# A change to a kernel

A Trainium2 kernel in raw Bass. Each change is traced through the code before it is run; then its result is given, and at the end why.

## The inputs

From the reference program:

~~~python
kernel_name = 'mk_sandwich_d1_jaxref_r8_52352d'
_drawn_inputs = setup_inputs
def setup_inputs(seed: int=0):
    np.random.seed(seed)
    _w = jnp.asarray
    def _L0_attn_setup():
        import jax, jax.numpy as jnp
        import numpy as np
        import math
        B, T, E = (2, 256, 256)
        G, QPG, D = (4, 4, 128)
        def sinusoidal_pe(t, d, dtype):
            pos = jnp.arange(t, dtype=jnp.float32)[:, None]
            i = jnp.arange(0, d, 2, dtype=jnp.float32)
            inv_freq = jnp.exp(-(jnp.log(10000.0) * i / d))
            ang = pos * inv_freq
            pe = jnp.zeros((t, d), dtype=jnp.float32)
            pe = pe.at[:, 0::2].set(jnp.sin(ang)).at[:, 1::2].set(jnp.cos(ang))
            return pe.astype(dtype)
        key = jax.random.key(seed)
        ks = jax.random.split(key, 6)
        s = lambda fan_in: 1.0 / math.sqrt(fan_in)
        return {'x': jax.random.normal(ks[0], (B, T, E), dtype=jnp.float32), 'wq': jax.random.uniform(ks[1], (E, G * QPG * D), jnp.float32, -s(E), s(E)), 'bq': jax.random.uniform(ks[2], (G * QPG * D,), jnp.float32, -s(E), s(E)), 'wkv': jax.random.uniform(ks[3], (E, 2 * G * D), jnp.float32, -s(E), s(E)), 'bkv': jax.random.uniform(ks[4], (2 * G * D,), jnp.float32, -s(E), s(E)), 'wo': jax.random.uniform(ks[5], (G * QPG * D, E), jnp.float32, -s(G * QPG * D), s(G * QPG * D))}
    _L0_attn_in = _L0_attn_setup()
    def _L0_ffn_setup():
        import jax, jax.numpy as jnp
        import numpy as np
        H = 256
        F = 176
        E = 64
        TOP_K = 6
        CAP = 64
        SCALE = 1.0
        F_SH = 2 * F
        B, S = (1, 256)
        key = jax.random.key(seed)
        ks = jax.random.split(key, 8)
        s = 0.02
        return {'hidden_states': jax.random.normal(ks[0], (B, S, H), jnp.float32), 'gate_w': jax.random.normal(ks[1], (E, H), jnp.float32) * s, 'w_gate': jax.random.normal(ks[2], (E, H, F), jnp.float32) * s, 'w_up': jax.random.normal(ks[3], (E, H, F), jnp.float32) * s, 'w_down': jax.random.normal(ks[4], (E, F, H), jnp.float32) * s, 'sh_gate': jax.random.normal(ks[5], (F_SH, H), jnp.float32) * s, 'sh_up': jax.random.normal(ks[6], (F_SH, H), jnp.float32) * s, 'sh_down': jax.random.normal(ks[7], (H, F_SH), jnp.float32) * s}
    _L0_ffn_in = _L0_ffn_setup()
    _d = {'L0_attn_x': _L0_attn_in['x'], 'L0_attn_wq': _L0_attn_in['wq'], 'L0_attn_bq': _L0_attn_in['bq'], 'L0_attn_wkv': _L0_attn_in['wkv'], 'L0_attn_bkv': _L0_attn_in['bkv'], 'L0_attn_wo': _L0_attn_in['wo'], 'L0_ffn_gate_w': _L0_ffn_in['gate_w'], 'L0_ffn_w_gate': _L0_ffn_in['w_gate'], 'L0_ffn_w_up': _L0_ffn_in['w_up'], 'L0_ffn_w_down': _L0_ffn_in['w_down'], 'L0_ffn_sh_gate': _L0_ffn_in['sh_gate'], 'L0_ffn_sh_up': _L0_ffn_in['sh_up'], 'L0_ffn_sh_down': _L0_ffn_in['sh_down']}
    _x0 = _d['L0_attn_x']
    _d['L0_attn_x'] = jax.random.normal(jax.random.fold_in(jax.random.key(seed), 1), (8, 512, 256), dtype=_x0.dtype)
    del _x0
    return _d
def setup_inputs(seed=0):
    import zlib
    import numpy as np
    out = dict(_drawn_inputs(seed))
    spreads = {}
    factors = {'L0_attn_bq': 2.822,
     'L0_ffn_gate_w': 3.506,
     'L0_ffn_w_gate': 2.861,
     'L0_ffn_w_up': 2.748,
     'L0_ffn_w_down': 2.758}
    for name, (base, spread) in spreads.items():
        noise = np.random.default_rng([zlib.crc32(name.encode()), seed]).standard_normal(out[name].shape)
        drawn = base * np.exp(spread * noise) if base else spread * noise
        out[name] = jnp.asarray(drawn.astype(out[name].dtype))
    for name, factor in factors.items():
        out[name] = (out[name] * factor).astype(out[name].dtype)
    return out
~~~

## The kernel

This version passes the check below. Parts that the changes do not touch are left out, as marked.

~~~python
from contextlib import ExitStack
import concourse.bass as bass
from concourse import mybir
F32 = mybir.dt.float32
F32R = mybir.dt.float32r
BF16 = mybir.dt.bfloat16
I32 = mybir.dt.int32
U32 = mybir.dt.uint32
ALU = mybir.AluOpType
ACT = mybir.ActivationFunctionType
AX = mybir.AxisListType.X
P = 128
TOP_K = 6
CAP = 64
EPS = 1e-5
MAGIC = 0x5F3759DF
BIG = 3.0e38
MASKED = -1.0e30
# ... lines 19 to 32 stand in the diff
    NF = len(FCH)
# ... lines 34 to 40 stand in the diff
    NP = NE // 2
    LAST = NB - 1
    assert T == 512 and E == 256 and F % 2 == 0 and NE == 64 and NQ == 16 and NG == 4 and NF == 3
    table = nc.dram_tensor("token_table", [NT + 1, ROW], F32, kind="Internal").ap()
    x2_dram = nc.dram_tensor("x2_rows", [NT, E], F32, kind="Internal").ap()
    sums = nc.dram_tensor("ffn_sums", [2 * SUMROWS, E], F32, kind="Internal").ap()
# ... lines 47 to 55 stand in the diff
        at = [0]
        base = nc.sbuf_usable_end - nc.sbuf_bytes_remaining
        at[0] = (base + 31) // 32 * 32
        def place(name, shape, dt):
            size = 4 if dt in (F32, F32R, I32, U32) else 2
            for n in shape[1:]:
                size *= n
            t = nc.alloc_sbuf_tensor_at(name, shape, dt, offset=at[0])
            at[0] += (size + 31) // 32 * 32
            return t
        weights_at = at[0]
        wq_h, wq_l = (place(f"wq_{s}", [P, EC, NQ * P], F32R) for s in "hl")
        wkv_h, wkv_l = (place(f"wkv_{s}", [P, EC, 2 * NG * P], F32R) for s in "hl")
        wkv_end = at[0]
        wo_h, wo_l = (place(f"wo_{s}", [P, NQ, E], F32R) for s in "hl")
        weights_end = at[0]
        sg_h, sg_l = (place(f"sg_{s}", [P, EC, FS], F32R) for s in "hl")
        su_h, su_l = (place(f"su_{s}", [P, EC, FS], F32R) for s in "hl")
        sd_h, sd_l = (place(f"sd_{s}", [P, NF, E], F32R) for s in "hl")
        gw = place("gw", [P, EC, 2, NE], F32R)
# ... lines 76 to 82 stand in the diff
        work_at = at[0]
        xn_h, xn_l = (place(f"xn_{s}", [P, EC, T], F32R) for s in "hl")
        k_h, k_l = (place(f"k_{s}", [P, NG, T], F32R) for s in "hl")
        v_h, v_l = (place(f"v_{s}", [P, TT, NG * P], F32R) for s in "hl")
        heads_at = at[0]
        q_sum = place("q_sum", [P, T], F32)
        q_h, q_l = (place(f"q_{s}", [P, 2, T], F32R) for s in "hl")
# ... lines 90 to 96 left out
        heads_end = at[0]
        xio = place("xio", [P, TT, E], F32)
        stage_at = at[0]
# ... lines 100 to 107 left out
        logit = place("logit", [P, 2, NE + 2], F32)
        top8 = place("top8", [P, 2, 8], F32)
        left = place("left", [P, 2, NE + 2], F32)
        mask = place("mask", [P, TT, NE], F32)
        soft = place("router_soft", [P, 3, TT], F32)
        rmax, psum_, pinv = (soft[:, k, :] for k in range(3))
        keys = place("keys", [P, CAP + T], F32)
        first = place("first", [P, CAP], F32)
# ... lines 116 to 118 left out
        zero_f = keys[:, CAP:CAP + ROW]
        end_at = at[0]
        assert end_at <= nc.sbuf_usable_end, (end_at, nc.sbuf_usable_end)
        at[0] = stage_at
        STG = 2048
# ... lines 124 to 148 stand in the diff
        x2b_h, x2b_l = (place(f"x2b_{s}", [P, EC, HT], F32R) for s in "hl")
        ab_h, ab_l = (place(f"ab_{s}", [P, NF, HT], F32R) for s in "hl")
# ... lines 151 to 167 stand in the diff
        lanes = [(x2_h, x2_l, a_h, a_l, sig, gated), (x2b_h, x2b_l, ab_h, ab_l, sig_b, gated_b)]
        def plain(ap):
            return ap.bitcast(F32)
        dma_const, dma_zero, dma_x = sem("dma_const"), sem("dma_zero"), sem("dma_x")
        dma_stage = [sem(f"dma_stage{i}") for i in range(3)]
        dma_x2, dma_rows, dma_x2in = sem("dma_x2"), sem("dma_rows"), sem("dma_x2in")
# ... lines 174 to 180 stand in the diff
        split_high, split_low = sem("split_high"), sem("split_low")
        exp_made, row_inv, prob_made = (sem(n) for n in ("exp_made", "row_inv", "prob_made"))
        pt_high, values_in = (sem(n) for n in ("pt_high", "values_in"))
        o_high, o_low, out_in, y0_out, y1_out = (
            sem(n) for n in ("o_high", "o_low", "out_in", "y0_out", "y1_out"))
        pos_high, pos_low = sem("pos_high"), sem("pos_low")
        xn_high, v_high, x2_high = sem("xn_high"), sem("v_high"), sem("x2_high")
        var_made, inv_made = sem("var_made"), sem("inv_made")
        x_normed, y_normed, x2_made, x2_normed = (
            sem(n) for n in ("x_normed", "y_normed", "x2_made", "x2_normed"))
        top_made, mask_made, router_exp, weights_made = (
            sem(n) for n in ("top_made", "mask_made", "router_exp", "weights_made"))
        tanh_made, gate_made, a_high, a_low = ([sem(f"{n}{k}") for k in range(2)]
                                               for n in ("tanh_made", "gate_made", "a_high", "a_low"))
        slots_made, slots_turned, index_made = sem("slots_made"), sem("slots_turned"), sem("index_made")
# ... lines 196 to 201 stand in the diff
        ring = [Chan(bank[n], sem(f"{n}_full"), sem(f"{n}_taken")) for n in RING]
        BESIDE = {
            (0, 0): ("v", 0, 0), (0, 1): ("v", 0, 1), (2, 1): ("yt", 0), (2, 2): ("yt", 1), (3, 1): ("k", 1),
            (4, 2): ("v", 1, 0), (5, 2): ("x2t", 0), (6, 0): ("rt", 0), (6, 1): ("v", 1, 1), (6, 2): ("k", 2),
            (7, 0): ("mt", 0), (7, 2): ("gu", 0, 0), (8, 1): ("gu", 0, 1), (8, 2): ("gu", 0, 2), (9, 0): ("sd", 0),
# ... lines 207 to 286 left out
        for c in range(EC):
            src = stage[c][:, 0:2 * NG * P].rearrange("p (g two d) -> p g two d", two=2, d=P)
# ... lines 289 to 312 left out
        parts.append((8, stage[2][0:rn, 0:E], sd_h[0:rn, whole, :], sd_l[0:rn, whole, :], 1.0))
# ... lines 314 to 317 left out
        ZERO_PER = 2048 // E * P
        NZ = 16 * (-(-(2 * SUMROWS - NT) // ZERO_PER) + 1)
        def sync_program(sp):
            def load_piece(n):
                if n >= 3:
                    sp.wait_ge(split_low, piece_end[n - 3])
                sources, rowsn, _ = pieces[n]
                for src, a, w in sources:
                    dst = stage[n % 3][0:rowsn, a:a + w]
                    if len(src.shape) == 3:
                        dst = dst.rearrange("p (c f) -> p c f", c=src.shape[1])
# ... lines 329 to 339 stand in the diff
            zero_left, per, n0 = 2 * SUMROWS - NT, ZERO_PER, NT
            while zero_left:
                m = min(per, zero_left)
                if m >= P:
                    m = m // P * P
                    sp.dma_start(sums[n0:n0 + m, :].rearrange("(p r) e -> p r e", p=P),
                                 zero_f[:, 0:E].rearrange("p (o e) -> p o e", o=1).to_broadcast([P, m // P, E])
                                 ).then_inc(dma_zero, 16)
                else:
                    sp.dma_start(sums[n0:n0 + m, :], zero_f[0:m, 0:E]).then_inc(dma_zero, 16)
                n0 += m
                zero_left -= m
            sp.dma_start(table[NT:NT + 1, :], zero_f[0:1, 0:ROW]).then_inc(dma_zero, 16)
            for n in range(6, len(pieces)):
                load_piece(n)
            def store_x2(b):
                sp.wait_ge(x2_made, b + 1)
                sp.dma_start(x2_rows[b], xio[:]).then_inc(dma_x2, 16)
# ... lines 358 to 364 stand in the diff
                sp.dma_start(table_rows[b], rows[:]).then_inc(dma_rows, 16)
            for b in range(NB):
                if b:
                    _, full, _, u = use("tx", b, 1)
# ... lines 369 to 373 left out
                if b < LAST:
                    if b:
                        sp.wait_ge(dma_x2, 16 * b)
                        sp.wait_ge(x2_normed, b)
                    else:
                        _, full, _, u = use("tx", 0, 1)
                        sp.wait_ge(full, u + 1)
# ... lines 381 to 440 stand in the diff
                return pe.matmul(o, l, r, start=start, stop=stop, skip_group_check=True)
            def mm3(o, l, r, start):
                mm(o, l[0], r[0], start=start)
                mm(o, l[0], r[1])
                return mm(o, l[1], r[0], stop=True)
            def turn_x(b, c):
# ... lines 447 to 450 left out
                for i in range(TT):
                    last = pe.transpose(bk[:, i * P:(i + 1) * P], xio[:, i, c * P:(c + 1) * P], ident[:])
                last.then_inc(full, 1)
            def project(bk, hi, lo, col):
                for c in range(EC):
# ... lines 456 to 463 left out
            def make_q(n):
# ... lines 465 to 467 left out
                if n % NQ == 0 and n:
                    for c in range(EC):
                        _, _, split_, u = use("tx", n // NQ, c)
# ... lines 471 to 514 left out
            def values(n, j):
                b, h = divmod(n, NQ)
                g = h // QPG
                _, _, low, u = use("t", n, j)
                pe.wait_ge(low, u + 1)
                if j == V_ORDER[0] and h % (2 * QPG) == 0:
                    _, _, taken, u = use("v", b, g // 2, 1)
                    pe.wait_ge(taken, u + 1)
                    _, _, taken, u = use("v", b, g // 2, 0)
# ... lines 524 to 558 left out
            def route(b, k):
# ... lines 560 to 562 left out
                _, _, split_, u = use("x2t", b, k)
                pe.wait_ge(split_, u + 1)
                for i in range(2):
                    o_ = bk[:, 2 * i * NE:2 * (i + 1) * NE]
# ... lines 567 to 606 left out
            for c in range(EC):
                _, _, taken, u = use("tx", 0, c)
# ... lines 609 to 647 left out
            turn_y(LAST, 0)
            turn_y(LAST, 1)
            for step in (turn_x2, route, turn_mask):
                for k in range(2):
                    step(LAST, k)
            gates = [(k, n) for n in range(NF) for k in range(2)]
            for k, n in gates[:EARLY]:
# ... lines 655 to 661 stand in the diff
                shared_down(LAST, k)
            def expert_turn(j):
# ... lines 664 to 669 stand in the diff
                    last = pe.transpose(bk[:, c * P:(c + 1) * P], src[:, :, c], ident[:])
                last.then_inc(x_turned, 1)
            def expert_in(j):
                r, bk = j % 2, bank[f"s{j % 2}"]
# ... lines 674 to 685 stand in the diff
                if j > 1:
                    pe.wait_ge(atr_made, j - 1)
                pe.wait_ge(act_made, j + 1)
                src = ag[r][:].rearrange("p (m c) -> p m c", c=2)
                for c in range(2):
                    last = pe.transpose(bk[0:F2, c * P:(c + 1) * P], src[:, :, c], ident[:])
                last.then_inc(act_turned, 1)
            def expert_out(j):
                r, bk = j % 2, bank[f"t{j % 2}"]
                if j > 1:
# ... lines 696 to 716 stand in the diff
                act.wait_ge(dma_stage[piece % 3], piece_in(piece))
                act.activation(hi, src, ACT.Copy, scale=scale).then_inc(split_high, 1)
            def xn_split(b, c):
                bk, full, _, u = use("tx", b, c)
                act.wait_ge(full, u + 1)
                act.activation(xn_h[:, c, :], bk[:], ACT.Copy).then_inc(xn_high, 1)
            def position(h_, step):
                _, _, taken, u = use(*step)
                act.wait_ge(taken, u + 1)
                act.activation(h_, q_sum[:], ACT.Copy).then_inc(pos_high, 1)
# ... lines 727 to 730 left out
            def make_v(b, half, s2):
                bk, full, _, u = use("v", b, half, s2)
                ng = NG // 2
                act.wait_ge(full, u + 1)
                act.activation(v_h[:, 2 * s2:2 * s2 + 2, half * ng * P:(half + 1) * ng * P],
                               bk[:].rearrange("p (s n) -> p s n", s=2), ACT.Copy).then_inc(v_high, 1)
            def exponentials(n, i):
                r = n % 2
                _, _, taken, u = use("s", n, i)
# ... lines 740 to 743 left out
            def turned_high(n, j):
                bk, full, _, u = use("t", n, j)
# ... lines 746 to 755 left out
            def y_out(b):
# ... lines 757 to 760 left out
                act.activation(ytr[:, 0, :], bank["y0"][:], ACT.Copy).then_inc(y0_out, 1)
# ... lines 762 to 768 left out
            def turn_x2(b, k):
                bk, full, _, u = use("x2t", b, k)
# ... lines 771 to 780 left out
            def gate_tanh_(b, k, n):
                bk, full, _, u = use("gu", b, k, n)
# ... lines 783 to 786 left out
            def gate_high(b, k, n):
                _, _, taken, u = use("gu", b, k, n)
# ... lines 789 to 795 left out
            def shared_down(b, k):
                bk, full, taken, u = use("sd", b, k)
                act.wait_ge(full, u + 1)
                act.activation(ytr[:, k, :].rearrange("p (i e) -> p i e", i=2),
                               bk[:].rearrange("p (i e) -> p i e", i=2), ACT.Copy).then_inc(taken, 1)
# ... lines 801 to 859 left out
            for n in range(NF):
                for k in range(2):
                    gate_up(LAST, k, n)
            for k in range(2):
                shared_down(LAST, k)
            def expert_turn(j):
                act.wait_ge(x_turned, j + 1)
                act.activation(xt[j % 2][:, :, :].rearrange("p c n -> p (c n)"), bank[f"y{j % 2}"][:, 0:EC * P],
                               ACT.Copy).then_inc(xt_made, 1)
            def expert_act(j):
                act.wait_ge(gate_in, j + 1)
                act.activation(ex[j % 2][:], bank[f"s{j % 2}"][:, 0:F], ACT.Tanh, scale=0.5).then_inc(gate_tanh, 1)
            def activations_turn(j):
                act.wait_ge(act_turned, j + 1)
                act.activation(atr[j % 2][0:F2, :, :].rearrange("p c n -> p (c n)"), bank["of"[j % 2]][0:F2, 0:2 * P],
# ... lines 875 to 893 stand in the diff
                for k in range(TT):
                    last = act.activation(fa[b][:, k, :], fa[b][:, k, :], ACT.Identity,
                                          scale=nw_[:, 1, k0 + k:k0 + k + 1], bias=nw_[:, 3, k0 + k:k0 + k + 1])
                last.then_inc(final_normed, 1)
        def vector_program(dve):
            steps = [0]
            def done(instruction):
                steps[0] += 1
                instruction.then_inc(vec_step, 1)
                dve.wait_ge(vec_step, steps[0])
            def split(n):
                _, src, hi, lo, scale = parts[n]
                dve.wait_ge(split_high, n + 1)
                dve.scalar_tensor_tensor(out=lo, in0=src, scalar=scale, in1=plain(hi), op0=ALU.mult, op1=ALU.subtract
# ... lines 908 to 938 left out
            def var_y(b):
                for k in range(2):
                    _, _, taken, u = use("yt", b, k)
# ... lines 942 to 956 left out
            def xn_split(b, c):
                bk, _, taken, _ = use("tx", b, c)
                dve.wait_ge(xn_high, 2 * b + c + 1)
                dve.tensor_tensor(xn_l[:, c, :], bk[:], plain(xn_h[:, c, :]), ALU.subtract).then_inc(taken, 1)
# ... lines 961 to 972 left out
            def make_v(b, half, s2):
                bk, _, taken, _ = use("v", b, half, s2)
# ... lines 975 to 990 left out
            def turned_low(n, j):
                h_, l_ = (q[:, inv[j]:inv[j + 1]] for q in (pt_h, pt_l))
                bk, _, taken, _ = use("t", n, j)
                dve.wait_ge(pt_high, 4 * n + TT - j)
                dve.tensor_tensor(l_, bk[:, 0:(TT - j) * P], plain(h_), ALU.subtract).then_inc(taken, 1)
            def output_low(n):
                g = n % NQ // QPG
                dve.wait_ge(o_high, n + 1)
                dve.scalar_tensor_tensor(out=o_l[:], in0=bank["o"][:], scalar=bkv_s[:, 2 * g + 1:2 * g + 2],
                                         in1=plain(o_h[:]), op0=ALU.add, op1=ALU.subtract).then_inc(o_low, 1)
            def y_out(b):
# ... lines 1002 to 1005 left out
                dve.tensor_copy(ytr[:, 1, :], bank["y1"][:]).then_inc(y1_out, 1)
            def turn_x2(b, k):
                bk, _, taken, _ = use("x2t", b, k)
# ... lines 1009 to 1012 left out
            def route(b, k):
# ... lines 1014 to 1021 left out
                dve.tensor_tensor(logit[:, :, 0:NE], halves[:, :, 0, :], left[:, :, 0:NE], ALU.add).then_inc(taken, 1)
# ... lines 1023 to 1031 left out
                dve.tensor_scalar(mask[:, k2, :], left[:, :, 0:NE], -BIG, None, ALU.is_equal).then_inc(mask_made, 1)
            def turn_mask(b, k):
# ... lines 1034 to 1038 left out
                dve.scalar_tensor_tensor(out=keys[0:NE, CAP + k * HT:CAP + (k + 1) * HT], in0=key_row[0:NE, :],
                                         scalar=float(NT - b * T - k * HT), in1=bk[0:NE, 0:HT],
                                         op0=ALU.add, op1=ALU.mult).then_inc(taken, 1)
                dve.wait_ge(router_exp, 2 * b + k + 1)
                done(dve.reciprocal(pinv[:, k2], psum_[:, k2]))
                for i in range(2):
                    o_ = rows[:, 2 * k + i, E:ROW]
                    last = dve.tensor_scalar(o_, o_, pinv[:, 2 * k + i:2 * k + i + 1], None, ALU.mult)
                last.then_inc(weights_made, 1)
            def pick(b, r):
                if r == 0:
                    for k in range(2):
                        _, _, taken, u = use("mt", b, k)
                        dve.wait_ge(taken, u + 1)
                o_, span = first[0:NE, 8 * r:8 * r + 8], keys[0:NE, :]
# ... lines 1054 to 1058 left out
            def gate_silu(b, k, n):
                bk, _, _, _ = use("gu", b, k, n)
# ... lines 1061 to 1065 left out
            def gate_up(b, k, n):
                bk, _, taken, _ = use("gu", b, k, n)
# ... lines 1068 to 1072 left out
                dve.scalar_tensor_tensor(out=lanes[lane][5][0:fn, :], in0=lanes[lane][4][0:fn, :], scalar=0.5,
                                         in1=bk[0:fn, HT:2 * HT], op0=ALU.mult, op1=ALU.mult).then_inc(taken, 1)
# ... lines 1075 to 1102 left out
            dve.tensor_scalar(bq_s[:], bq_s[:], S4, None, ALU.mult).then_inc(consts_made, 1)
# ... lines 1104 to 1160 left out
            var_y(LAST)
            norm_y(LAST)
            var_x2(LAST)
            norm_x2(LAST)
            for step in (turn_x2, route, turn_mask):
                for k in range(2):
                    step(LAST, k)
# ... lines 1168 to 1192 stand in the diff
                x_ = ex[r][:]
                dve.wait_ge(dma_g[j % NX], 16 * (j // NX + 1))
                for u in range(2):
                    q = slice(u * CAP, (u + 1) * CAP)
                    e = E + 2 * j + u
                    last = dve.tensor_scalar(half_w[r][q, :], xg[j % NX][q, e:e + 1], 0.5, None, ALU.mult)
                last.then_inc(half_made, 1)
                dve.wait_ge(half_made, j + 1)
                dve.wait_ge(gate_tanh, j + 1)
                done(dve.scalar_tensor_tensor(out=x_, in0=x_, scalar=1.0, in1=gate, op0=ALU.add, op1=ALU.mult))
                if j > 1:
                    dve.wait_ge(act_turned, j - 1)
# ... lines 1205 to 1214 stand in the diff
                if b == 0:
                    dve.wait_ge(dma_x2in, 16 * NB)
                dve.tensor_tensor(fa[b][:], fa[b][:], fx[b][:], ALU.add).then_inc(final_made, 1)
            add_sums(0)
            add_sums(1)
            for p in range(NB // 2):
                for b in (2 * p + 2, 2 * p + 3):
                    if b < NB:
                        add_sums(b)
                dve.wait_ge(sum_pool, 2 * p + 2)
                dve.wait_ge(sum_dve, 2 * p + 2)
                if p > 1:
                    dve.wait_ge(final_normed, 2 * p - 2)
                variance([fa[b][:, k, :] for b in (2 * p, 2 * p + 1) for k in range(TT)],
# ... lines 1229 to 1234 left out
        def gpsimd_program(pool):
            steps, variances = [0], [0]
            def done(instruction):
                steps[0] += 1
                instruction.then_inc(pool_step, 1)
                pool.wait_ge(pool_step, steps[0])
# ... lines 1241 to 1269 left out
            def add_x(b):
                pool.wait_ge(dma_x, 16 * x_again(b))
                pool.wait_ge(y_normed, b + 1)
                pool.tensor_tensor(xio[:], xio[:], rows[:, :, 0:E], ALU.add).then_inc(x2_made, 1)
            def gate_low(b, k, n):
                lane, fn = lane_of(b, k), FCH[n][1]
                pool.wait_ge(a_high[lane], NF * nth(b, k) + n + 1)
                _, _, ah, al, _, ac = lanes[lane]
# ... lines 1278 to 1319 left out
            add_x(LAST)
            for r in range(3):
                newton(nw, TT, r)
            pool.wait_ge(index_made, 1)
            pool.wait_ge(dma_rows, 16 * NB)
            pool.wait_ge(dma_zero, NZ)
            def gather(j):
                if j >= NX:
                    pool.wait_ge(half_made, j - NX + 1)
                pool.indirect_dma_start(
# ... lines 1330 to 1344 stand in the diff
                for k in range(2):
                    gate_low(LAST, k, n)
            for j in range(NP):
                if j + NX - 1 < NP:
                    gather(j + NX - 1)
# ... lines 1350 to 1356 stand in the diff
            for p in range(NB // 2):
                for b in (2 * p + 2, 2 * p + 3):
                    if b < NB:
                        add_sums(b)
# ... lines 1361 to 1366 left out
                done(pool.tensor_tensor(nwt[:, 3, :], fmv[p % 2][:, :, 0:1].rearrange("p i o -> p (i o)"),
                                        nwt[:, 1, :], ALU.mult))
                pool.tensor_scalar(nwt[:, 3, :], nwt[:, 3, :], -1.0, None, ALU.mult).then_inc(bias_made, 1)
        block = ctx.enter_context(nc.Block())
        @block.sync
        def _(e):
            sync_program(e)
        @block.gpsimd
        def _(e):
            gpsimd_program(e)
        @block.scalar
        def _(e):
            scalar_program(e)
        @block.vector
        def _(e):
            vector_program(e)
        @block.tensor
        def _(e):
            tensor_program(e)
def shape_constants(T, d, NT, cap):
    import numpy as np
    half = T // 2
    pos = np.arange(T, dtype=np.float32)[:, None]
    i = np.arange(0, d, 2, dtype=np.float32)
    inv_freq = np.exp(-(np.log(np.float32(10000.0)) * i / np.float32(d))).astype(np.float32)
    ang = (pos * inv_freq).astype(np.float32)
    pe = np.zeros((T, d), np.float32)
    pe[:, 0::2], pe[:, 1::2] = np.sin(ang), np.cos(ang)
# ... lines 1395 to 1403 stand in the diff
    from concourse.bass_utils import run_bass_kernel_spmd
    a = {k: np.asarray(v) for k, v in inputs.items()}
    x = a["L0_attn_x"]
    B, T, E = x.shape
    nq = a["L0_attn_wq"].shape[1] // P
    arrays = {
        "x": x,
        "wq": a["L0_attn_wq"],
        "bqT": a["L0_attn_bq"].reshape(nq, P).T,
        "wkv": a["L0_attn_wkv"],
# ... lines 1414 to 1422 stand in the diff
        "consts": shape_constants(T, P, B * T, CAP),
    }
    arrays = {k: np.ascontiguousarray(v) for k, v in arrays.items()}
    nc = bacc.Bacc("TRN2", target_bir_lowering=False, num_devices=1)
    args = [nc.dram_tensor(f"in_{k}", v.shape, mybir.dt.from_np(v.dtype), kind="ExternalInput").ap()
            for k, v in arrays.items()]
    out = nc.dram_tensor("out_0", x.shape, F32, kind="ExternalOutput").ap()
    build(nc, *args, out)
    r = run_bass_kernel_spmd(nc, [{f"in_{k}": v for k, v in arrays.items()}], core_ids=[0])
    return r.results[0]["out_0"]
~~~

## The check

Each version is built for the chip and then run in the instruction-level simulator with its race detector on. The run must end, and the outputs must be finite and agree with the reference within bounds. A version can fail by a data race, a semaphore race, a deadlock, NaN or inf, wrong values, a read of memory that it has not written, or a refusal by the build. The simulator fills memory that was never written with NaN and refuses most reads of bytes that still belong to an earlier tile.

## Change 1, to the kernel above

~~~diff
--- before.py
+++ after.py
@@ -19,14 +19,14 @@
 class Chan:
     def __init__(self, bank, full, taken):
         self.bank, self.full, self.taken = bank, full, taken
-def build(nc, x, wq, bqT, wkv, bkvT, wo, gwT, w_gate, w_up, w_down, sgT, suT, sdT, consts, out):
+def build(nc, x, wq, bqT, wkv, bkvT, wo, gwT, w_in, w_out, sgT, suT, sdT, consts, out):
     NB, T, E = x.shape
     NQ = wq.shape[1] // P
     NG = wkv.shape[1] // (2 * P)
     QPG = NQ // NG
     TT = T // P
     EC = E // P
-    NE, _, F = w_gate.shape
+    NE, F = 2 * w_in.shape[0], w_in.shape[4] // 2
     FS = sgT.shape[1]
     NT = NB * T
     FCH = [(f, min(P, FS - f)) for f in range(0, FS, P)]
@@ -34,7 +34,7 @@
     HT = T // 2
     F2 = F // 2
     ROW = E + NE
-    TRASH = CAP
+    TRASH = 2 * CAP
     SUMROWS = NT + TRASH
     S4 = float(P) ** -0.25
     N = NB * NQ
@@ -47,9 +47,11 @@
     x_rows = x.rearrange("b (i p) e -> b p i e", p=P)
     x2_rows = x2_dram.rearrange("(b i p) e -> b p i e", p=P, i=TT)
     table_rows = table[0:NT, :].rearrange("(b i p) e -> b p i e", p=P, i=TT)
-    sum_rows = [sums[a * SUMROWS:a * SUMROWS + NT, :].rearrange("(b i p) e -> b p i e", p=P, i=TT)
+    ffn_rows = sums[0:NT, :].rearrange("(b i p) e -> b p i e", p=P, i=TT)
+    x2_runs = x2_dram.rearrange("(b p i) e -> b p i e", p=P, i=TT)
+    sum_runs = [sums[a * SUMROWS:a * SUMROWS + NT, :].rearrange("(b p i) e -> b p i e", p=P, i=TT)
                 for a in range(2)]
-    out_rows = out.rearrange("b (i p) e -> b p i e", p=P)
+    out_runs = out.rearrange("b (p i) e -> b p i e", p=P)
     with ExitStack() as ctx:
         def sem(name):
             return ctx.enter_context(nc.semaphore(name))
@@ -76,7 +78,7 @@
         ident = place("ident", [P, P], F32)
         pe_t = place("pe_t", [P, T], F32)
         key_row = place("key_row", [P, HT], F32)
-        slot_row = place("slot_row", [P, CAP], F32)
+        copy_at = place("copy_at", [P, 2], F32)
         causal = place("causal", [P, T], F32)
         bq_s = place("bq_s", [P, NQ], F32)
         bkv_s = place("bkv_s", [P, 2 * NG], F32)
@@ -124,25 +126,32 @@
         stage = [place(f"stage{i}", [P, STG], F32) for i in range(3)]
         assert at[0] <= stage_end
         at[0] = weights_at
-        NW = 16
+        NW, NWA = 12, 8
         w_gu, w_dn, w_where = [], [], []
         for s in range(NW):
-            w_gu.append(place(f"w_gu{s}", [P, 2, 2 * F], F32))
-            w_dn.append(place(f"w_dn{s}", [P, 2, E], F32))
+            if s == NWA:
+                assert at[0] <= weights_end
+                at[0] = work_at
+            w_gu.append(place(f"w_gu{s}", [P, 2, EC, 2 * F], F32))
+            w_dn.append(place(f"w_dn{s}", [P, 2, 2, E], F32))
             w_where.append(at[0])
-        assert at[0] <= weights_end
+        atr = [place(f"atr{i}", [P, 2, P], F32) for i in range(2)]
+        assert at[0] <= heads_at
+        at[0] = stage_at
+        NX, ND = 8, 4
+        dsum = [place(f"dsum{i}", [P, E], F32) for i in range(ND)]
         at[0] = heads_at
-        NX, ND = 5, 3
         xg = [place(f"xg{i}", [P, ROW], F32) for i in range(NX)]
         xt = [place(f"xt{i}", [P, EC, P], F32) for i in range(2)]
         ex = [place(f"ex{i}", [P, F], F32) for i in range(2)]
         half_w = [place(f"half_w{i}", [P, 1], F32) for i in range(2)]
         ag = [place(f"ag{i}", [P, F], F32) for i in range(2)]
-        atr = [place(f"atr{i}", [P, 2, P], F32) for i in range(2)]
-        dsum = [place(f"dsum{i}", [P, E], F32) for i in range(ND)]
         tok2 = place("tok2", [P, 2 * CAP], F32)
         sct2 = place("sct2", [P, 2 * CAP], F32)
-        empty = place("empty", [P, CAP], F32)
+        aside2 = place("aside2", [P, 2 * CAP], F32)
+        second = place("second", [P, 3, NP], F32)
+        same = [place(f"same{i}", [P, CAP], F32) for i in range(2)]
+        twice = [place(f"twice{i}", [P, 1], F32) for i in range(2)]
         idx_g = place("idx_g", [P, NP], I32)
         idx_s = place("idx_s", [P, NP], I32)
         after_experts = at[0]
@@ -151,17 +160,18 @@
         sig_b = place("sig_b", [P, HT], F32)
         gated_b = place("act_b", [P, HT], F32)
         assert at[0] <= heads_end, (at[0], heads_end)
-        at[0] = after_experts
-        NFB = 4
+        at[0] = heads_at
         fa = [place(f"fa{b}", [P, TT, E], F32) for b in range(NB)]
         fstat = [place(f"fstat{i}", [P, 2 * TT, 6], F32) for i in range(2)]
         fmv = [place(f"fmv{i}", [P, 2 * TT, 2], F32) for i in range(2)]
         fnw = [place(f"fnw{i}", [P, 4, 2 * TT], F32) for i in range(2)]
-        fb = [place(f"fb{i}", [P, TT, E], F32) for i in range(2)]
         assert at[0] <= end_at, (at[0], end_at)
+        at[0] = weights_at
+        fb = [place(f"fb{b}", [P, TT, E], F32) for b in range(NB)]
+        assert at[0] <= weights_end
         at[0] = work_at
-        fb += [place(f"fb{i}", [P, TT, E], F32) for i in range(2, NFB)]
         fx = [place(f"fx{b}", [P, TT, E], F32) for b in range(NB)]
+        assert at[0] <= heads_at
         RING = ("s0", "t0", "s1", "t1", "f")
         bank = {n: ctx.enter_context(nc.psum_tensor(f"bank_{n}", [P, 512], F32))
                 for n in ("s0", "s1", "t0", "t1", "o", "y0", "y1", "f")}
@@ -174,7 +184,7 @@
         dma_ffn = [sem(f"dma_ffn{k}") for k in range(2)]
         dma_w = [sem(f"dma_w{s}") for s in range(NW)]
         dma_g = [sem(f"dma_g{i}") for i in range(NX)]
-        dma_s, dma_out = sem("dma_s"), sem("dma_out")
+        dma_s, dma_out = [sem(f"dma_s{i}") for i in range(2)], sem("dma_out")
         dma_f = [sem(f"dma_f{b}") for b in range(NB)]
         zero_made = sem("zero_made")
         consts_made = sem("consts_made")
@@ -196,6 +206,8 @@
         x_turned, xt_made, gate_in, gate_tanh, half_made, act_made, act_turned, atr_made, down_in, d_made = (
             sem(f"e_{n}") for n in ("x_turned", "xt_made", "gate_in", "gate_tanh", "half_made", "act_made",
                                     "act_turned", "atr_made", "down_in", "d_made"))
+        same_made, target_made, second_made, same_in = (
+            sem(f"e_{n}") for n in ("same_made", "target_made", "second_made", "same_in"))
         sum_pool, sum_dve, bias_made, final_normed, final_made = (
             sem(n) for n in ("sum_pool", "sum_dve", "bias_made", "final_normed", "final_made"))
         vec_step, pool_step = sem("vec_step"), sem("pool_step")
@@ -329,11 +341,12 @@
                     sp.dma_start(dst, src).then_inc(dma_stage[n % 3], 16)
             sp.dma_start(xio[:], x_rows[0]).then_inc(dma_x, 16)
             c0 = 0
-            for t, n in ((ident, P), (pe_t, T), (key_row, HT), (slot_row, CAP), (causal[:, T - P:T], P)):
+            for t, n in ((ident, P), (pe_t, T), (key_row, HT), (causal[:, T - P:T], P)):
                 sp.dma_start(t[:, 0:n], consts[:, c0:c0 + n]).then_inc(dma_const, 16)
                 c0 += n
             sp.dma_start(bq_s[:], bqT).then_inc(dma_const, 16)
             sp.dma_start(bkv_s[:], bkvT).then_inc(dma_const, 16)
+            sp.dma_start(copy_at[:], consts[:, c0:c0 + 2]).then_inc(dma_const, 16)
             for n in range(6):
                 load_piece(n)
             sp.wait_ge(zero_made, 1)
@@ -358,7 +371,7 @@
             def store_ffn(b, k):
                 _, _, taken, u = use("sd", b, k)
                 sp.wait_ge(taken, u + 1)
-                sp.dma_start(sum_rows[0][b, :, 2 * k:2 * k + 2, :],
+                sp.dma_start(ffn_rows[b, :, 2 * k:2 * k + 2, :],
                              ytr[:, k, :].rearrange("p (i e) -> p i e", i=2)).then_inc(dma_ffn[k], 16)
             def store_rows(b):
                 sp.wait_ge(weights_made, 2 * b + 2)
@@ -381,60 +394,47 @@
                     sp.dma_start(xio[:], x_rows[b + 1]).then_inc(dma_x, 16)
                 if b:
                     store_ffn(b - 1, 1)
-            def load_expert(e):
-                s = e % NW
-                if e >= NW:
-                    sp.wait_ge(down_in, (e - NW) // 2 + 1)
-                for k, w in enumerate((w_gate, w_up)):
-                    sp.dma_start(w_gu[s][:, :, k * F:(k + 1) * F],
-                                 w[e].rearrange("(p c) f -> p c f", c=2)).then_inc(dma_w[s], 16)
-                sp.dma_start(w_dn[s][0:F2, :, :],
-                             w_down[e].rearrange("(p c) h -> p c h", c=2)).then_inc(dma_w[s], 16)
+            def load_pair(j):
+                s = j % NW
+                if j >= NW:
+                    sp.wait_ge(down_in, j - NW + 1)
+                sp.dma_start(w_gu[s][:], w_in[j]).then_inc(dma_w[s], 16)
+                sp.dma_start(w_dn[s][0:F2], w_out[j]).then_inc(dma_w[s], 16)
             sp.wait_ge(dma_x2, 16 * LAST)
             sp.wait_ge(x2_normed, LAST)
             sp.dma_start(xio[:], x_rows[LAST]).then_inc(dma_x, 16)
             _, full, _, u = use("q", N - 1)
             sp.wait_ge(full, u + 1)
-            for e in range(NW):
-                if w_where[e] > wkv_end:
+            for j in range(NWA):
+                if w_where[j] > wkv_end:
                     sp.wait_ge(out_in, N)
-                load_expert(e)
+                load_pair(j)
             sp.wait_ge(out_in, N)
             sp.wait_ge(values_in, 4 * N)
-            for b in range(LAST):
-                sp.dma_start(fx[b][:], x2_rows[b]).then_inc(dma_x2in, 16)
+            for j in range(NWA, NW):
+                load_pair(j)
             store_x2(LAST)
             store_rows(LAST)
             store_ffn(LAST, 0)
             store_ffn(LAST, 1)
-            for j in range(NP):
-                for u in range(2):
-                    if 2 * j + u + NW < NE:
-                        load_expert(2 * j + u + NW)
-                if j == 1:
-                    sp.wait_ge(dma_x2, 16 * NB)
-                    sp.dma_start(fx[LAST][:], x2_rows[LAST]).then_inc(dma_x2in, 16)
+            for j in range(NW, NP):
+                load_pair(j)
+            sp.wait_ge(dma_x2, 16 * NB)
+            sp.wait_ge(down_in, NP // NW * NW)
+            for b in range(NB):
+                sp.dma_start(fx[b][:], x2_runs[b]).then_inc(dma_x2in, 16)
             def load_sums(b):
-                if b >= NFB:
-                    sp.wait_ge(sum_pool, b - NFB + 1)
-                    sp.wait_ge(sum_dve, b - NFB + 1)
-                sp.dma_start(fa[b][:], sum_rows[0][b]).then_inc(dma_f[b], 16)
-                sp.dma_start(fb[b % NFB][:], sum_rows[1][b]).then_inc(dma_f[b], 16)
+                sp.dma_start(fa[b][:], sum_runs[0][b]).then_inc(dma_f[b], 16)
+                sp.dma_start(fb[b][:], sum_runs[1][b]).then_inc(dma_f[b], 16)
             def store_out(b):
                 sp.wait_ge(final_made, b + 1)
-                sp.dma_start(out_rows[b], fa[b][:]).then_inc(dma_out, 16)
-            sp.wait_ge(dma_s, 16 * NP)
-            for b in range(NFB):
+                sp.dma_start(out_runs[b], fa[b][:]).then_inc(dma_out, 16)
+            for i in range(2):
+                sp.wait_ge(dma_s[i], 16 * (NP // 2))
+            for b in range(NB):
                 load_sums(b)
-            for p in range(NB // 2):
-                for b in (2 * p + NFB, 2 * p + 1 + NFB):
-                    if b < NB:
-                        load_sums(b)
-                if p:
-                    store_out(2 * p - 2)
-                    store_out(2 * p - 1)
-            store_out(NB - 2)
-            store_out(NB - 1)
+            for b in range(NB):
+                store_out(b)
             sp.wait_ge(dma_out, 16 * NB)
         def tensor_program(pe):
             def mm(o, l, r, start=False, stop=False):
@@ -655,7 +655,8 @@
                 gate_up(LAST, k, n)
             pe.wait_ge(slots_made, 1)
             pe.transpose(bank["o"][:, 0:NE], tok2[0:NE, :], ident[0:NE, 0:NE])
-            pe.transpose(bank["o"][:, NE:2 * NE], sct2[0:NE, :], ident[0:NE, 0:NE]).then_inc(slots_turned, 1)
+            pe.transpose(bank["o"][:, NE:2 * NE], sct2[0:NE, :], ident[0:NE, 0:NE])
+            pe.transpose(bank["o"][:, 2 * NE:3 * NE], aside2[0:NE, :], ident[0:NE, 0:NE]).then_inc(slots_turned, 1)
             for k, n in gates[EARLY:]:
                 gate_up(LAST, k, n)
             for k in range(2):
@@ -664,6 +665,9 @@
                 bk = bank[f"y{j % 2}"]
                 if j > 1:
                     pe.wait_ge(xt_made, j - 1)
+                    pe.wait_ge(same_made, j - 1)
+                mm(bk[CAP:2 * CAP, EC * P:EC * P + CAP], ident[0:NE, 2 * j:2 * j + 1].to_broadcast([NE, CAP]),
+                   tok2[0:NE, 0:CAP], start=True, stop=True)
                 pe.wait_ge(dma_g[j % NX], 16 * (j // NX + 1))
                 src = xg[j % NX][:, 0:E].rearrange("p (m c) -> p m c", c=EC)
                 for c in range(EC):
@@ -674,12 +678,11 @@
                 if j > 1:
                     pe.wait_ge(act_made, j - 1)
                 pe.wait_ge(xt_made, j + 1)
+                pe.wait_ge(dma_w[j % NW], 32 * (j // NW + 1))
                 for u in range(2):
-                    e = 2 * j + u
-                    pe.wait_ge(dma_w[e % NW], 48 * (e // NW + 1))
                     for c in range(EC):
                         last = mm(bk[u * CAP:(u + 1) * CAP, 0:2 * F], xt[r][:, c, u * CAP:(u + 1) * CAP],
-                                  w_gu[e % NW][:, c, :], start=c == 0, stop=c == EC - 1)
+                                  w_gu[j % NW][:, u, c, :], start=c == 0, stop=c == EC - 1)
                 last.then_inc(gate_in, 1)
             def activations_turn(j):
                 r, bk = j % 2, bank["of"[j % 2]]
@@ -696,21 +699,28 @@
                     pe.wait_ge(d_made, j - 1)
                 pe.wait_ge(atr_made, j + 1)
                 for u in range(2):
-                    e = 2 * j + u
                     for c in range(2):
                         last = mm(bk[u * CAP:(u + 1) * CAP, 0:E], atr[r][0:F2, c, u * CAP:(u + 1) * CAP],
-                                  w_dn[e % NW][0:F2, c, :], start=c == 0, stop=c == 1)
+                                  w_dn[j % NW][0:F2, u, c, :], start=c == 0, stop=c == 1)
                 last.then_inc(down_in, 1)
+            def add_second(j):
+                pe.wait_ge(target_made, j + 1)
+                pe.wait_ge(second_made, j + 1)
+                mm(bank[f"t{j % 2}"][0:CAP, 0:E], same[j % 2][CAP:2 * CAP, :], dsum[j % ND][CAP:2 * CAP, :], stop=True
+                   ).then_inc(same_in, 1)
             expert_turn(0)
             expert_turn(1)
             expert_in(0)
             for j in range(NP):
                 if j + 2 < NP:
                     expert_turn(j + 2)
+                if j:
+                    add_second(j - 1)
                 activations_turn(j)
                 if j + 1 < NP:
                     expert_in(j + 1)
                 expert_out(j)
+            add_second(NP - 1)
         def scalar_program(act):
             def split(n):
                 piece, src, hi, _, scale = parts[n]
@@ -875,19 +885,26 @@
                                ACT.Copy).then_inc(atr_made, 1)
             def expert_out(j):
                 if j >= ND:
-                    act.wait_ge(dma_s, 16 * (j - ND + 1))
+                    act.wait_ge(dma_s[j % 2], 16 * ((j - ND) // 2 + 1))
                 act.wait_ge(down_in, j + 1)
-                act.activation(dsum[j % ND][:], bank[f"t{j % 2}"][:, 0:E], ACT.Copy).then_inc(d_made, 1)
+                act.activation(dsum[j % ND][CAP:2 * CAP, :], bank[f"t{j % 2}"][CAP:2 * CAP, 0:E], ACT.Copy
+                               ).then_inc(second_made, 1)
+            def first_out(j):
+                act.wait_ge(same_in, j + 1)
+                act.activation(dsum[j % ND][0:CAP, :], bank[f"t{j % 2}"][0:CAP, 0:E], ACT.Copy).then_inc(d_made, 1)
             expert_turn(0)
             expert_turn(1)
             expert_act(0)
             for j in range(NP):
                 if j + 2 < NP:
                     expert_turn(j + 2)
+                if j:
+                    first_out(j - 1)
                 activations_turn(j)
                 if j + 1 < NP:
                     expert_act(j + 1)
                 expert_out(j)
+            first_out(NP - 1)
             for b in range(NB):
                 nw_, k0 = fnw[b // 2 % 2], b % 2 * TT
                 act.wait_ge(bias_made, b // 2 + 1)
@@ -1168,25 +1185,42 @@
             for r in range(CAP // 8):
                 pick(LAST, r)
             key = keys[0:NE, 0:CAP]
+            slot = key_row[0:NE, 0:2 * CAP]
             for u in range(2):
-                last = dve.tensor_scalar(tok2[0:NE, u * CAP:(u + 1) * CAP], key, -1.0, float(NT), ALU.mult, ALU.add)
-            done(dve.scalar_tensor_tensor(out=empty[0:NE, :], in0=key, scalar=0.0, in1=slot_row[0:NE, :],
-                                          op0=ALU.is_equal, op1=ALU.mult))
+                at_ = slice(u * CAP, (u + 1) * CAP)
+                dve.tensor_scalar(tok2[0:NE, at_], key, -1.0, float(NT), ALU.mult, ALU.add)
+                last = dve.scalar_tensor_tensor(out=aside2[0:NE, at_], in0=key, scalar=0.0, in1=slot[:, at_],
+                                                op0=ALU.is_equal, op1=ALU.mult)
+            done(last)
+            done(dve.scalar_tensor_tensor(out=sct2[0:NE, :], in0=tok2[0:NE, :], scalar=copy_at[0:NE, 0:1],
+                                          in1=aside2[0:NE, :], op0=ALU.add, op1=ALU.subtract))
+            dve.scalar_tensor_tensor(out=aside2[0:NE, :], in0=sct2[0:NE, :], scalar=copy_at[0:NE, 1:2],
+                                     in1=slot, op0=ALU.subtract, op1=ALU.add).then_inc(slots_made, 1)
+            dve.wait_ge(slots_turned, 1)
+            turned = bank["o"][:, 0:3 * NE].rearrange("p (k j two) -> p k j two", k=3, two=2)
             for u in range(2):
-                last = dve.scalar_tensor_tensor(out=sct2[0:NE, u * CAP:(u + 1) * CAP], in0=tok2[0:NE, 0:CAP],
-                                                scalar=float(u * SUMROWS), in1=empty[0:NE, :],
-                                                op0=ALU.add, op1=ALU.add)
-            last.then_inc(slots_made, 1)
-            dve.wait_ge(slots_turned, 1)
-            for k, o_ in enumerate((idx_g, idx_s)):
-                src = bank["o"][:, k * NE:(k + 1) * NE].rearrange("p (j two) -> p j two", two=2)
-                for u in range(2):
-                    at_ = slice(u * CAP, (u + 1) * CAP)
-                    last = dve.tensor_copy(o_[at_, :], src[at_, :, u])
-            last.then_inc(index_made, 1)
+                at_ = slice(u * CAP, (u + 1) * CAP)
+                dve.tensor_copy(idx_g[at_, :], turned[at_, 0, :, u])
+            dve.tensor_copy(idx_s[0:CAP, :], turned[0:CAP, 1, :, 0])
+            at_ = slice(CAP, 2 * CAP)
+            dve.tensor_copy(second[at_, 0:2, :], turned[at_, 0:2, :, 1])
+            dve.tensor_scalar(second[at_, 2, :], turned[at_, 2, :, 1], -1.0, None, ALU.mult).then_inc(index_made, 1)
+            dve.wait_ge(index_made, 1)
             for n in range(NF):
                 for k in range(2):
                     gate_up(LAST, k, n)
+            def targets(j):
+                r, at_ = j % 2, slice(CAP, 2 * CAP)
+                if j > 1:
+                    dve.wait_ge(same_in, j - 1)
+                dve.wait_ge(x_turned, j + 1)
+                dve.tensor_scalar(same[r][at_, :], bank[f"y{r}"][at_, EC * P:EC * P + CAP], second[at_, 0, j:j + 1],
+                                  None, ALU.is_equal).then_inc(same_made, 1)
+                dve.wait_ge(same_made, j + 1)
+                done(dve.tensor_reduce(twice[r][at_, :], same[r][at_, :], AX, ALU.max))
+                dve.scalar_tensor_tensor(out=idx_s[at_, j:j + 1], in0=twice[r][at_, :], scalar=second[at_, 2, j:j + 1],
+                                         in1=second[at_, 1, j:j + 1], op0=ALU.mult, op1=ALU.add
+                                         ).then_inc(target_made, 1)
             def expert_act(j):
                 r, bk = j % 2, bank[f"s{j % 2}"]
                 gate, up = bk[:, 0:F], bk[:, F:2 * F]
@@ -1205,10 +1239,11 @@
                 dve.scalar_tensor_tensor(out=ag[r][:], in0=x_, scalar=half_w[r][:], in1=up, op0=ALU.mult,
                                          op1=ALU.mult).then_inc(act_made, 1)
             for j in range(NP):
+                targets(j)
                 expert_act(j)
             def add_sums(b):
                 dve.wait_ge(dma_f[b], 32)
-                dve.tensor_tensor(fa[b][:, TT - 1:TT, :], fa[b][:, TT - 1:TT, :], fb[b % NFB][:, TT - 1:TT, :], ALU.add
+                dve.tensor_tensor(fa[b][:, TT - 1:TT, :], fa[b][:, TT - 1:TT, :], fb[b][:, TT - 1:TT, :], ALU.add
                                   ).then_inc(sum_dve, 1)
             def residual_out(b):
                 dve.wait_ge(final_normed, b + 1)
@@ -1330,15 +1365,16 @@
                     xg[j % NX][:], None, table, bass.IndirectOffsetOnAxis(idx_g[:, j:j + 1].bitcast(U32), 0)
                 ).then_inc(dma_g[j % NX], 16)
             def scatter(j):
-                if j:
-                    pool.wait_ge(dma_s, 16 * j)
-                else:
+                if j > 1:
+                    pool.wait_ge(dma_s[j % 2], 16 * (j // 2))
+                elif not j:
                     pool.wait_ge(dma_ffn[0], 16 * NB)
                     pool.wait_ge(dma_ffn[1], 16 * NB)
+                pool.wait_ge(target_made, j + 1)
                 pool.wait_ge(d_made, j + 1)
                 pool.indirect_dma_start(
                     sums, bass.IndirectOffsetOnAxis(idx_s[:, j:j + 1].bitcast(U32), 0), dsum[j % ND][:], None,
-                    compute_op=ALU.add).then_inc(dma_s, 16)
+                    compute_op=ALU.add).then_inc(dma_s[j % 2], 16)
             for j in range(NX - 1):
                 gather(j)
             for n in range(NF):
@@ -1350,7 +1386,7 @@
                 scatter(j)
             def add_sums(b):
                 pool.wait_ge(dma_f[b], 32)
-                pool.tensor_tensor(fa[b][:, 0:TT - 1, :], fa[b][:, 0:TT - 1, :], fb[b % NFB][:, 0:TT - 1, :], ALU.add
+                pool.tensor_tensor(fa[b][:, 0:TT - 1, :], fa[b][:, 0:TT - 1, :], fb[b][:, 0:TT - 1, :], ALU.add
                                    ).then_inc(sum_pool, 1)
             add_sums(0)
             add_sums(1)
@@ -1395,9 +1431,18 @@
     ident = np.eye(d, dtype=np.float32)
     pe_t = (pe.T * np.float32(float(d) ** -0.25)).astype(np.float32)
     keys = np.broadcast_to(-np.arange(half, dtype=np.float32), (d, half))
-    slots = np.broadcast_to(np.arange(cap, dtype=np.float32), (d, cap))
+    copy_of = (np.arange(d) // 2 % 2 * (NT + 2 * cap)).astype(np.float32)
+    copy_at = np.stack([copy_of, copy_of + NT], axis=1).astype(np.float32)
     causal = np.where(np.arange(d)[None, :] > np.arange(d)[:, None], MASKED, 0.0).astype(np.float32)
-    return np.ascontiguousarray(np.concatenate([ident, pe_t, keys, slots, causal], axis=1))
+    return np.ascontiguousarray(np.concatenate([ident, pe_t, keys, causal, copy_at], axis=1))
+def pairs_in(w_gate, w_up):
+    import numpy as np
+    both = np.concatenate([w_gate, w_up], axis=2)
+    n, e, f = both.shape
+    return both.reshape(n // 2, 2, e // 2, 2, f).transpose(0, 2, 1, 3, 4)
+def pairs_out(w_down):
+    n, f, e = w_down.shape
+    return w_down.reshape(n // 2, 2, f // 2, 2, e).transpose(0, 2, 1, 3, 4)
 def kernel(**inputs):
     import numpy as np
     import concourse.bacc as bacc
@@ -1414,9 +1459,8 @@
         "bkvT": a["L0_attn_bkv"].reshape(-1, P).T,
         "wo": a["L0_attn_wo"],
         "gwT": a["L0_ffn_gate_w"].T,
-        "w_gate": a["L0_ffn_w_gate"],
-        "w_up": a["L0_ffn_w_up"],
-        "w_down": a["L0_ffn_w_down"],
+        "w_in": pairs_in(a["L0_ffn_w_gate"], a["L0_ffn_w_up"]),
+        "w_out": pairs_out(a["L0_ffn_w_down"]),
         "sgT": a["L0_ffn_sh_gate"].T,
         "suT": a["L0_ffn_sh_up"].T,
         "sdT": a["L0_ffn_sh_down"].T,
~~~

### Trace

1. Hunks in order.
 - Signature and shapes: `w_in`, `w_out`, `NE`, `F`; `TRASH` 64→128, so SUMROWS = 4096+128 = 4224.
 - Views `ffn_rows`, `x2_runs`, `sum_runs`, `out_runs`.
 - `slot_row` becomes `copy_at`.
 - Layout: 12 pair slots (8 over the weights, 4 at `work_at`), `atr` after them, `dsum` at `stage_at`, `xg` ×8, `fa` at `heads_at`, `fb` at `weights_at`, `fx` at `work_at`.
 - Semaphores: `dma_s` split in two; `same_made`, `target_made`, `second_made`, `same_in` are new.
 - Sync: constants, `load_pair`, late `fx`, and sum loads without ring waits.
 - Tensor: a third slot transpose, a token broadcast into y banks, `add_second`.
 - Scalar: `expert_out` halved, `first_out` new.
 - Vector: index construction, `targets`.
 - Pool: scatter waits by parity.
 - Host: constants, pair packing.

2. Packing. `both` is (64,256,352); reshape and transpose give (32,128,2,2,352), with row e = 2p+c, as the old `(p c) f` view had. `w_out` is (32,88,2,2,256). `w_in.shape[4] // 2` = 176, NE = 64. The matmul reads `w_gu[..][:, u, c, :]`, which matches.

3. Space in bytes. One slot is 5632 + 4096 = 9728. Eight make 77824, under 32768+16384+32768 = 81920. Four more make 38912, and `atr` adds 2048: 40960. The work region is 8192+16384+16384 = 40960, an exact fit. The heads block: 10240+2048+1408+64+1408+3·512+384+512+64+256 = 17920, against 17984 before, so the second lane still fits. `fb` and `fx` take 32768 each. `fa` with its statistics takes 33920 from `heads_at`; the heads region holds at least 30208 and `xio` adds 4096, so it ends before `stage_at`.

4. Constants. Columns are ident, pe_t, keys, causal, copy_at; loads take 128, 512, 256, 128, 2 in that order. DMA count is 4+2+1 = 7, as before. Zeroing: 2·4224−4096 = 4352 rows, four DMAs of 1024 and one of 256, plus the table row: 6, and NZ = 16·(5+1) agrees.

5. Do the new weight loads overwrite attention operands? Slots 0–4 end at 48640, below `wkv_end` at 49152, after the last q projection; later ones wait `out_in, N`. Slots 8–11 wait also `values_in, 4 * N`. These are the waits under which the old `fx` loads already covered most of that area, and attention's reads of k and v come before them. `atr` over the tail of v is written after `act_turned`, which PE raises after all value matmuls; the skill states that matmuls complete in program order.

6. Slot reuse and the final buffers. `load_pair(12)` waits `down_in` ≥ 1; PE waits 32, then 64, on a slot. Pairs 24–31 use slots 0–7, so slots 8–11 are last read by pair 23, and `sp.wait_ge(down_in, NP // NW * NW)` = 24 closes `fx`. `fa` and `fb` load after both `dma_s` reach 256, that is after every scatter, hence after all `d_made` and `target_made`.

7. Indices. For expert e, copy offset is (e//2 %2)·4224, the pair's parity. A full slot gets tok+offset. An empty one has key 0, tok 4096, aside = −s, so the target is 4096+s+offset with s in 0..127: unique, inside TRASH. `aside2` then holds sct − offset − 4096 − s; negated and multiplied by `twice`, it moves a shared second-half slot to 4096+s+offset. Empty second slots match empty first ones and stay on their own row, 4096+s+offset. All are exact in fp32. In-place use of `aside2` follows `done`.

8. The sum for shared tokens. lhsT = same[k,m] with K on partitions 64–127, rhs = dsum rows 64–127, output partitions 0–63 of bank t. No start flag: does it accumulate? `expert_out(j)` set the bits of quadrants 0–1 with its u=0 group; u=1 clears only quadrants 2–3, because the skill page on PSUM makes a zero region bank × quadrants. Between it and `add_second(j)` PE touches bank y only. Bits remain set, so the add happens. ACT's read of rows 64–127 precedes through `second_made`; `first_out` follows `same_in`; the next use of the bank waits `d_made`.

9. Token broadcast. lhsT is ident column 2j broadcast to 64 columns, so every output row is tok2[2j, 0:64], at y bank columns 256–319, rows 64–127. `tok2` is ready through `slots_made`. The mm runs before the `dma_g` wait. Its bank's previous reader is `y_out(LAST)`; `turn_y(LAST, …)` precedes on PE and has to consume that output, its wait being left out. For j > 1, `xt_made` and `same_made` cover the two readers.

10. Is bank y shared by two engines without order? ACT `expert_turn(j)` reads columns 0–255 and DVE `targets(j)` columns 256–319, both after `x_turned` ≥ j+1. For j = 1, DVE has first passed `gate_tanh` ≥ 1, raised by ACT after its turns 0 and 1. For j ≥ 2, `gate_tanh` ≥ j comes from ACT's `expert_act(j-1)`, issued after turn j. For j = 0 nothing printed orders the two. Both are reads on disjoint columns, no bytes change; the PSUM page nevertheless counts reads by two engines in one bank × quadrant as a collision on silicon. It is a real exposure, and whether the simulator's detector counts two reads is not stated.

11. Deadlock. PE trip j: turn(j+2) needs `same_made` j+1, from targets(j), which needs `same_in` j−1, from add_second(j−2), issued in trip j−1. targets(j) also follows expert_act(j−1), whose `gate_in` j was issued in trip j−2. add_second(j−1) needs `second_made` j from ACT's trip j−1. Gathers run seven ahead on `half_made`. Last: `add_second(31)` and `first_out(31)` follow the loops. No cycle.

12. Scatter overlap. scatter(j) and scatter(j−1) can be in flight together, but they target different copies by parity; scatter(2) waits `dma_s[0]` ≥ 16, scatter(31) waits `dma_s[1]` ≥ 240. `dsum` reuse at j=4 waits `dma_s[0]` ≥ 16, scatter 0; at j=5 `dma_s[1]` ≥ 16, scatter 1. `xg` reuse: `half_made` now follows `x_turned` through targets, so PE has read the rows.

13. `dsum` over `stage_at`: the tenants at lines 100–107 are left out. If they were rows, the gather's `dma_rows` wait covers them; if x2 operands, PE order does. A tenancy of `ytr` with its last store in flight cannot be settled from the page.

14. Final order. Runs `(p i)` are used alike for both sums, x2 and output, and the normalisation is per token, so the rows agree.

15. Weighing. No printed line gives wrong values, an unmet wait or an overflow. The riskiest new accesses are the y0 read pair at j = 0, closed for later j by `gate_tanh`, and the unseen tenant under `dsum`. The accumulation into bank t, the subtlest arithmetic, is closed by `pe.wait_ge(second_made, j + 1)` and the kept bits. A pass is forecast; if it fails, a data race is likeliest.

Verdict before the run: it passes the check (chance of passing: 66 in 100).

### Result

The version failed with a data race.

~~~text
PsumBankConflict: PSUM bank conflict (core 0): Activation READ(bank_y0) and the earlier DVE READ(bank_y0) both use PSUM bank 5, partitions 64-95, and nothing orders them: the earlier instruction is DVE instruction #3219 and engine Activation is only synchronized with DVE instructions through #3218.
Prior Instruction I-12174 : DVE TensorScalarPtr wait:S[e_x_turned]>=1 out=[dt.float32@same0_158_set+4096:[[64, 64], [1, 64]]] in=[dt.float32@bank_y0_set+33024:[[512, 64], [1, 64]], dt.float32@second_157_set+6144:[[96, 64], [1, 1]]] op0=AluOpType.is_equal reverse0=False op1=AluOpType.bypass reverse1=False apply_transpose=False is_tensor_scalar_addr=False is_scalar_tensor_tensor=False is_tensor_tensor_scan=False negate_second_output=False  update:S[e_same_made]++1
Current Instruction I-6388 : ACT Activation wait:S[e_x_turned]>=1 out=[dt.float32@xt0_146_set:[[256, 128], [1, 256]]] in=[dt.float32@bank_y0_set:[[512, 128], [1, 256]], 0, 1, 0] func=ActivationFunctionType.Copy  update:S[e_xt_made]++1
~~~

## Trying a fix

Step 10 found this fault for pair 0: DVE instruction #3219 is the `same0` comparison in `targets(0)`, I-6388 is ACT's copy in `expert_turn(0)`. Both wait only for `e_x_turned` ≥ 1 and read `bank_y0`, PSUM bank 5, partitions 64-95 included, so DVE must follow `xt_made`.

~~~diff
--- before.py
+++ after.py
@@ -1215,4 +1215,5 @@
                     dve.wait_ge(same_in, j - 1)
                 dve.wait_ge(x_turned, j + 1)
+                dve.wait_ge(xt_made, j + 1)
                 dve.tensor_scalar(same[r][at_, :], bank[f"y{r}"][at_, EC * P:EC * P + CAP], second[at_, 0, j:j + 1],
                                   None, ALU.is_equal).then_inc(same_made, 1)
~~~

`xt_made` reaches j+1 when ACT's read of the bank completes, so the comparison follows it; for j+2, PE's wait on `same_made` orders the opposite direction. ACT issues turn j in trip j-2, before anything that needs `targets(j)`, so no cycle arises. No space or semaphore is added. What remains is a fault this one hid, such as an unseen tenant under `dsum` or an unprinted wait. Chance of passing: 82 in 100.

The patched version passed the check.

The run confirms that ordering DVE's read after ACT's ends the reported conflict; the patched version was not run on a chip. The patch cures the fault and gives up only the overlap of the two y-bank reads for pair 0: later pairs were already ordered by `gate_tanh`. The forecast's "ACT issues turn j in trip j-2" fails for pairs 0 and 1, whose turns precede the loop; still no cycle arises. No other printed place needs the wait.

## Why change 1 failed

The deciding rule is in the Trainium skill's PSUM page: two different engines collide when they access one bank and 32-partition quadrant together, even when both only read and their columns are disjoint. The unordered accesses alone fail the check.

Before the change ACT's `expert_turn` was the only reader of the y banks in the expert loop, so its wait for `x_turned` and PE's wait for `xt_made` were enough. The token columns gave these banks a second reader.

A chip can be harmed where the reads overlap: the page reports error status 1004 and wrong data mostly reaching colliding readers, here `xt` or `same`. Not run on a chip.

The trace in hindsight. Step 10 found the pair and the missing order: "For j = 0 nothing printed orders the two." It then discounted it with "no bytes change" and with the remark that whether the detector counts two reads "is not stated". Unchanged bytes are no defence by the PSUM rule the step itself cited, and an exposure left open on that rule should have been forecast as a failure. Step 15 repeated the error: it named the j = 0 pair, offered the closure for later j, and forecast a pass.

Step 3 also miscounts: `fa`, `fstat`, `fmv` and `fnw` total 32768 + 384 + 128 + 256 = 33536 bytes, not 33920; the fit still holds. Step 6 stops short with "32, then 64": slots 0–7 are filled a third time, for pairs 24–31, and PE waits 96 there, which the loads do reach.

Step 13's doubt about `dsum` concerns a placement that the patched version keeps, and that version passed the check.

To carry over. When a change lets two of TensorE, ScalarE and VectorE access the same PSUM bank and quadrant, find what orders the two accesses on every trip, the first included. A shared wait on a third engine's semaphore does not order them, and disjoint columns or read-only use do not excuse a missing order.
